# A change to a kernel

A Trainium2 kernel in raw Bass. Each change is traced through the code before it is run; then its result is given, and at the end why.

## The inputs

The reference program's inputs, by name, type and shape:

~~~text
x: float32 [16, 128, 256]
ctx_1024: float32 [16, 128, 256]
g_xattn: float32 [2]
g_ffn: float32 [2]
L0_xattn_Wq: float32 [256, 256]
L0_xattn_bq: float32 [256]
L0_xattn_Wk: float32 [256, 256]
L0_xattn_bk: float32 [256]
L0_xattn_Wv: float32 [256, 256]
L0_xattn_bv: float32 [256]
L0_xattn_Wo: float32 [256, 256]
L0_xattn_bo: float32 [256]
L0_ffn_shared_w1: float32 [512, 256]
L0_ffn_shared_w2: float32 [256, 512]
L0_ffn_expert_w1: float32 [8, 512, 256]
L0_ffn_expert_w2: float32 [8, 256, 512]
L0_ffn_router_w: float32 [8, 256]
L0_ffn_ln_gamma: float32 [256]
L0_ffn_ln_beta: float32 [256]
L1_xattn_gamma_media: float32 [256]
L1_xattn_beta_media: float32 [256]
L1_xattn_gamma_lat: float32 [256]
L1_xattn_beta_lat: float32 [256]
L1_xattn_Wq: float32 [256, 1024]
L1_xattn_bq: float32 [1024]
L1_xattn_Wkv: float32 [256, 2048]
L1_xattn_bkv: float32 [2048]
L1_xattn_Wo: float32 [1024, 256]
L1_xattn_bo: float32 [256]
L1_ffn_proj_w: float32 [8, 256]
L1_ffn_proj_b: float32 [8]
L1_ffn_expert_bias: float32 [8]
L1_ffn_fc1_w: float32 [8, 512, 256]
L1_ffn_fc1_b: float32 [8, 512]
L1_ffn_fc2_w: float32 [8, 256, 512]
L1_ffn_fc2_b: float32 [8, 256]
L1_ffn_sh1_w: float32 [1024, 256]
L1_ffn_sh1_b: float32 [1024]
L1_ffn_sh2_w: float32 [256, 1024]
L1_ffn_sh2_b: float32 [256]
~~~

## The kernel

This version passes the check below. Parts that the changes do not touch are left out, as marked.

~~~python
from contextlib import ExitStack
import concourse.bass as bass
from concourse import mybir
F32 = mybir.dt.float32
F32R = mybir.dt.float32r
BF16 = mybir.dt.bfloat16
I32 = mybir.dt.int32
U32 = mybir.dt.uint32
ALU = mybir.AluOpType
ACT = mybir.ActivationFunctionType
AX = mybir.AxisListType
P = 128
LN_EPS = 1e-5
PARTS3 = ((0, 0), (0, 1), (1, 0))
def at_least(eng, sem, value):
    if isinstance(value, int) and value <= 0:
        return
    eng.wait_ge(sem, value)
# ... lines 19 to 29 left out
    def step(self, ins):
        ins.then_inc(self.sem, 1)
        self.n += 1
        self.eng.wait_ge(self.sem, self.base + self.n)
def norm_length(twice):
    return 15 + (twice > 0)
def norm_step(dve, n, stats, mean, rstd, tmp, twice):
# ... lines 37 to 50 left out
        ins = dve.scalar_tensor_tensor(out=v[:, 0:twice], in0=a[:, 0:twice], scalar=LN_EPS, in1=v[:, 0:twice], op0=ALU.mult, op1=ALU.add)
# ... lines 52 to 62 left out
def norm_steps(dve, s, stats, mean, rstd, tmp, twice):
    for n in range(norm_length(twice)):
        s.step(norm_step(dve, n, stats, mean, rstd, tmp, twice))
def program(nc, A, out):
    NB, S, D = A["x"].shape
    assert S == P and D == 256
    KD = D // P
    ctx = ExitStack()
    def sb(name, shape, dt=F32, where=ctx, side="left"):
        return where.enter_context(nc.sbuf_tensor(name, shape, dt, side=side))
# ... lines 73 to 76 left out
    with ctx:
        x_sb = sb("x_sb", [P, NB, D])
        m1 = sorted_tokens(nc, A, NB, D)
        rows = sb("rows", [P, NB, D])
        ctx_sb = rows[:, :, 0:D]
        ident = sb("ident", [P, P])
        gates = sb("gates", [P, 4])
        mean, rstd, stats = sb("mean", [P, 2 * NB]), sb("rstd", [P, 2 * NB]), sb("stats", [P, 2 * NB, 6])
        nt2 = [sb(f"norm_tmp{i}", [P, 2 * NB]) for i in range(3)]
        (x_mean, c_mean), (x_rstd, c_rstd) = ((t[:, 0:NB], t[:, NB:2 * NB]) for t in (mean, rstd))
        x_stats, c_stats = stats[:, 0:NB, :], stats[:, NB:2 * NB, :]
        nt = [t[:, 0:NB] for t in nt2]
        g = dict(nc=nc, A=A, sb=sb, ps=ps, sem=sem, NB=NB, D=D, KD=KD, x_sb=x_sb, ctx_sb=ctx_sb, ident=ident,
                 gates=gates, x_mean=x_mean, x_rstd=x_rstd, c_mean=c_mean, c_rstd=c_rstd,
                 x_stats=x_stats, c_stats=c_stats, nt=nt)
        cleared = set()
        with ExitStack() as over, ExitStack() as ahead, ExitStack() as early:
            NE, F, _ = A["L0_ffn_expert_w1"].shape
            KF = F // P
            m0 = dict(w1t=sb("m0_w1t", [P, NE + 1, KD, F], F32R, early), w2t=sb("m0_w2t", [P, NE + 1, KF, D], F32R, early),
                      s1=sb("m0_s1", [P, NE + 1, KF], F32, early), s2=sb("m0_s2", [P, NE + 1, D], F32, early),
                      gamma=sb("m0_gamma", [P, KD], F32, early), beta=sb("m0_beta", [P, KD], F32, early),
                      router=sb("m0_router", [P, KD, NE], F32, early), zeros=sb("m0_zeros", [P, D], F32, early),
                      ones=sb("m0_ones", [P, P], F32, early), upper=sb("m0_upper", [P, P], F32, early),
                      xg=nc.dram_tensor("m0_sorted", ((NB + NE) * P, D), F32, kind="Internal").ap())
# ... lines 102 to 110 left out
        feed_forward_1(nc, A, sb, ps, sem, NB, D, KD, x_sb, ident, gates, x_stats, x_mean, x_rstd, nt, m1, m, out)
def attention_0(nc, A, sb, ps, sem, NB, D, KD, x_sb, ctx_sb, ident, gates, x_mean, x_rstd, c_mean, c_rstd,
                x_stats, c_stats, nt, m0, both):
    NH = 16
    HD = D // NH
    NG = 4
    NQK, NV = 3, 4
    NE, F = A["L0_ffn_expert_w1"].shape[:2]
    KF = F // P
    NHALF, NRAW = 2 * (NE + 1), 3
    w1t, w2t, s1, s2, ones, zeros, xg = (m0[n] for n in ("w1t", "w2t", "s1", "s2", "ones", "zeros", "xg"))
    with ExitStack() as c:
        W = {n: sb(f"a0_w{n}", [P, KD, D], F32, c) for n in "qkvo"}
        bqk = sb("a0_bqk", [P, 2, KD], F32, c)
        bv, bo = sb("a0_bv", [P, D], F32, c), sb("a0_bo", [P, D], F32, c)
# ... lines 126 to 130 left out
        ones2 = sb("a0_ones2", [P, 2, 2 * HD], F32, c)
# ... lines 132 to 135 left out
        bkm, mask = sb("a0_bkm", [P, KD, 2], F32, c), sb("a0_mask", [P, 2], F32, c)
        v2 = [sb(f"a0_v2{i}", [P, NH // 2, 4 * HD], F32, c) for i in range(NV)]
        nmax = sb("a0_nmax", [P, NG, NG], F32, c)
        nmw = sb("a0_nmw", [P, NG, 32], F32R, c)
        nmT = sb("a0_nmT", [P, P], F32R, c)
        pT = [sb(f"a0_pT{i}", [P, NG, NG, P], F32, c) for i in range(2)]
        rec = sb("a0_rec", [P, 2, P], F32, c)
        raw = [sb(f"t_raw{i}", [P, KF * D], F32, c) for i in range(NRAW)]
# ... lines 144 to 154 stand in the diff
        psX = ps("a0_psX", [P, 4, P], F32, c)
# ... lines 156 to 169 stand in the diff
        def half(h):
            e, w = divmod(h, 2)
            return (NE if e == 0 else e - 1), w, (KF, D) if w == 0 else (KD, F)
        def due(h):
            return 0 <= h < NHALF
        def second(h):
            return h // 2
        def there(i):
            return 0 <= i < NB
        with nc.Block() as block:
            @block.sync
            def _(sp):
# ... lines 182 to 218 stand in the diff
            def _(pool):
                pool.memset(ident[:], 0.0).then_inc(s["ident_zero"], 1)
                pool.iota(pidx[:], pattern=[[0, 1]], base=0, channel_multiplier=1).then_inc(s["pidx_done"], 1)
                pool.wait_ge(s["ident_zero"], 1)
                pool.affine_select(out=ident[:], in_=ident[:], compare_op=ALU.not_equal, fill=1.0, base=0,
                                   pattern=[[-1, P]], channel_multiplier=1).then_inc(s["ident_done"], 1)
                for b in range(NV):
                    pool.memset(v2[b][:], 0.0)
                pool.memset(nmw[:].bitcast(F32), 0.0)
                pool.memset(ones2[:, 0, 0:HD], 1.0)
                pool.memset(ones2[:, 0, HD:2 * HD], 0.0)
                pool.memset(ones2[:, 1, 0:HD], 0.0)
                pool.memset(ones2[:, 1, HD:2 * HD], 1.0).then_inc(s["zeroed"], 1)
                pool.memset(zeros[:], 0.0).then_inc(s["const_done"], 1)
                pool.memset(ones[:], 1.0).then_inc(s["const_done"], 1)
                pool.wait_ge(s["const_done"], 2)
                pool.affine_select(out=m0["upper"][:], in_=ones[:], compare_op=ALU.is_gt, fill=0.0, base=0,
                                   pattern=[[1, P]], channel_multiplier=-1).then_inc(s["const_done"], 1)
                def residual(i):
                    pool.wait_ge(s["xn_done"], i + 1)
                    if i == 0:
                        pool.wait_ge(s["bo_done"], 1)
                    pool.tensor_tensor(x_sb[:, i, :], x_sb[:, i, :], bo[:], ALU.add).then_inc(s["resid_done"], 1)
                def below(h):
                    e, w, (rows, width) = half(h)
                    pool.wait_ge(s["thr_done"], h + 1)
                    at_least(pool, s["tern_done"], h)
                    for n in range(rows):
# ... lines 247 to 282 stand in the diff
                    for m in range(2):
                        for par in range(2):
                            ins = act.activation(km[i % NQK][:, m, par, :], psQ[:, 1, m, :], ACT.Identity, bias=bkm[:, m, par:par + 1],
                                                 scale=mask[:, par:par + 1])
                    ins.then_inc(s["qk_out"], 1)
                def maxima(i):
                    act.wait_ge(s["nmt_done"], i + 1)
                    at_least(act, s["st_done"], 2 * i)
                    act.activation(nmT[:], psX[:, 0, :], ACT.Copy).then_inc(s["nmc_done"], 1)
# ... lines 292 to 298 left out
                def magnitudes(h):
                    e, w, (rows, width) = half(h)
                    act.wait_ge(raw_in[h % NRAW], h // NRAW * 16 + 16)
                    at_least(act, s["mag_done"], h - 1)
                    at_least(act, s["sum_done"], h)
                    for n in range(rows):
                        ins = act.activation(unused[:, n * width:(n + 1) * width], raw[h % NRAW][:, n * width:(n + 1) * width], ACT.Abs, accum_out=sums[h % 2][:, n:n + 1])
                    ins.then_inc(s["sum_done"], 1)
                def keep(h):
                    e, w, _ = half(h)
                    act.wait_ge(s["turned"], h + 1)
                    dst = w1t[:, e, :, :].rearrange("p k f -> p (k f)") if w == 0 else w2t[:, e, :, :].rearrange("p k f -> p (k f)")
                    act.activation(dst, psQ[:].rearrange("p a m t -> p (a m t)").bitcast(BF16), ACT.Copy).then_inc(s["kept"], 1)
# ... lines 312 to 347 stand in the diff
                dve.tensor_copy(pmod[:], pidx[:])
                k.step(dve.tensor_scalar(mask[:, 1:2], podd[:], 1.0 / HD, None, ALU.mult))
                k.step(dve.tensor_scalar(mask[:, 0:1], mask[:, 1:2], -1.0, 1.0, ALU.mult, ALU.add))
                for hl in range(2):
                    for g in range(NG):
                        ins = dve.tensor_scalar(pick[:, hl, g:g + 1], pmod[:], float(NG * hl + g), None, ALU.is_equal)
# ... lines 354 to 364 stand in the diff
                                      ALU.subtract, ALU.mult).then_inc(s["xn_done"], 1)
                def values(i):
# ... lines 367 to 372 stand in the diff
                        ins = dve.tensor_tensor(v2[i % NV][:, :, 3 * HD * par:3 * HD * par + HD],
                                                psV[:, 0, :].rearrange("p (n a d) -> p n a d", a=2, d=HD)[:, :, par, :],
                                                bv[:].rearrange("p (n a d) -> p n a d", a=2, d=HD)[:, :, par, :], ALU.add)
                    ins.then_inc(s["vs_done"], 1)
# ... lines 377 to 382 left out
                def split(i):
                    dve.wait_ge(s["max_done"], 2 * i + 2)
                    if i == 0:
                        dve.wait_ge(s["zeroed"], 1)
                    at_least(dve, s["nmt_done"], i)
                    dve.tensor_copy(nmw[:, :, 0:NG], nmax[:]).then_inc(s["nm_hi"], 1)
                    dve.wait_ge(s["nm_hi"], i + 1)
                    dve.tensor_tensor(nmw[:, :, NG:2 * NG], nmax[:], nmw[:, :, 0:NG].bitcast(F32), ALU.subtract).then_inc(s["nm_done"], 1)
                def heads_out(i):
                    dve.wait_ge(s["pv_done"], i + 1)
                    dve.reciprocal(rec[:], psO[:, 1, :, :]).then_inc(s["rec_done"], 1)
                    dve.wait_ge(s["rec_done"], i + 1)
                    at_least(dve, s["y_done"], i - 1)
                    dve.tensor_tensor(oT[i % 2][:], psO[:, 0, :, :], rec[:], ALU.mult).then_inc(s["o_done"], 1)
                def residual(i):
                    dve.wait_ge(s["y_done"], i + 1)
                    dve.wait_ge(s["resid_done"], i + 1)
                    dve.scalar_tensor_tensor(out=x_sb[:, i, :], in0=psV[:, 1, :], scalar=gates[:, 0:1],
                                             in1=x_sb[:, i, :], op0=ALU.mult, op1=ALU.add).then_inc(s["x_done"], 1)
                def statistics(i):
                    dve.wait_ge(s["x_done"], i + 1)
# ... lines 404 to 413 stand in the diff
                    dve.wait_ge(s["mag_done"], h + 1)
                    dve.tensor_scalar(thr[h % 2][:, 0:rows], mag, 0.5, None, ALU.mult)
                    dve.tensor_scalar(nthr[h % 2][:, 0:rows], mag, -0.5, None, ALU.mult).then_inc(s["thr_done"], 1)
                def signs(h):
                    e, w, (rows, width) = half(h)
                    dve.wait_ge(s["neg_done"], h + 1)
                    at_least(dve, s["turned"], h - 1)
                    for n in range(rows):
                        own = slice(n * width, (n + 1) * width)
# ... lines 423 to 430 stand in the diff
                    if there(t + 1):
                        values(t + 1)
# ... lines 433 to 456 stand in the diff
                steps(step)
            @block.tensor
            def _(pe):
# ... lines 460 to 471 stand in the diff
                    ins.then_inc(s["tx_done"], 1)
                def value(i):
                    pe.wait_ge(s["txc_done"], i + 1)
                    if i == 0:
                        pe.wait_ge(s["w_in0"], 48)
                    at_least(pe, s["vs_done"], i)
                    at_least(pe, s["x_done"], i - 4)
                    for a in range(KD):
                        ins = pe.matmul(psV[:, 0, :], xcT[i % 2][:, 2 + a, :], W["v"][:, a, :], start=(a == 0), stop=(a == KD - 1))
# ... lines 481 to 487 stand in the diff
                                ins = pe.matmul(psQ[:, w, m, :], W[key][:, a, m * P:(m + 1) * P], xcT[i % 2][:, 2 * w + a, :],
                                                start=(a == 0), stop=(a == KD - 1))
                    ins.then_inc(s["qk_done"], 1)
                def scores(i, ph, less, less_ph):
                    now, then = there(i), there(less)
                    b, lb = i % NQK, less % NQK
                    if now and ph == 0:
                        pe.wait_ge(s["qk_out"], i + 1)
                    if now:
                        at_least(pe, s["max_done"], 2 * i + ph)
                    if then and less_ph == 0:
                        pe.wait_ge(s["nmc_done"], less + 1)
# ... lines 500 to 503 left out
                    own, other = (2 * ph, 2 * ph + 1), (2 * less_ph, 2 * less_ph + 1)
                    for m in range(2):
# ... lines 506 to 508 left out
                        for g in (2 * m, 2 * m + 1) if then else ():
                            for r in other:
                                pe.matmul(psT[r % 2][:, g, :], km[lb][rows(r), m, g % 2, :], q[lb][rows(r), m, :],
                                          start=(g == 0), stop=False, skip_group_check=True)
                    if now:
                        ins.then_inc(s["s_done"], 1)
                    for g in range(NG) if then else ():
                        for r in other:
                            ins = pe.matmul(psT[r % 2][:, g, :], sel[32 * r:32 * r + 2 * NG, g, :], nmT[32 * r:32 * r + 2 * NG, :],
                                            start=False, stop=True, skip_group_check=True)
                    if then:
                        ins.then_inc(s["st_done"], 1)
# ... lines 521 to 527 stand in the diff
                    pe.wait_ge(s["vs_done"], i + 1)
# ... lines 529 to 542 stand in the diff
                    pe.wait_ge(s["vs_done"], min(i + 5, NB))
                    at_least(pe, s["x_done"], i)
                    if i == 0:
                        pe.wait_ge(s["w_in1"], 16)
                    for a in range(KD):
                        ins = pe.matmul(psV[:, 1, :], oT[i % 2][:, a, :], W["o"][:, a, :], start=(a == 0), stop=(a == KD - 1))
                    ins.then_inc(s["y_done"], 1)
# ... lines 550 to 556 stand in the diff
                    out_t = psQ[:].rearrange("p a m t -> p (a m t)").bitcast(BF16).rearrange("p (a t) -> p a t", t=P)
                    for a in range(width // P):
                        for n in range(rows):
# ... lines 560 to 577 stand in the diff
                    scores(t, 1, t - 1, 0)
                    if there(t + 2):
                        turn_in(t + 2)
                    if there(t - 3):
# ... lines 582 to 592 stand in the diff
    shift, turn = 1, 0
    while shift < n:
        dve.tensor_copy(b[:, 0:shift], a[:, 0:shift])
        s.step(dve.tensor_tensor(b[:, shift:n], a[:, shift:n], a[:, 0:n - shift], ALU.add))
# ... lines 597 to 600 left out
def mixture_0(nc, A, sb, ps, sem, NB, D, KD, x_sb, ctx_sb, ident, gates, x_mean, x_rstd, c_mean, c_rstd,
# ... lines 602 to 604 left out
    KF = F // P
    NT = NB + NE
    SH = NE
    w1t, w2t, s1, s2, gamma, beta, router, ones, upper, xg = (
# ... lines 609 to 613 left out
    NH = A["L1_xattn_bq"].shape[0] // P
    weights = dict(bq=sb("a1_bq", [P, NH], F32, over, "right"), bk=sb("a1_bk", [P, NH], F32, over, "right"),
                   bv=sb("a1_bv", [P, NH], F32, over, "right"), bo=sb("a1_bo", [P, D], F32, over, "right"),
                   gam=sb("a1_gam", [P, 2, D], F32, over, "right"), bet=sb("a1_bet", [P, 2, D], F32, over, "right"))
    with ExitStack() as c:
        owner = sb("m0_owner", [P, NT], I32, c)
        scattered = [sem(f"m0_scattered{i}") for i in range(2)]
        front_0(nc, sb, ps, sem, NB, NT, D, KD, KF, NE, x_sb, ident, gates, x_stats, x_mean, x_rstd, nt, NB - 3, n_sb,
                prob, pos, owner, w1t, w2t, s1, s2, gamma, beta, router, ones, upper, xg, scattered, cleared)
        weights.update(o=sb("a1_rawo", [P, A["L1_xattn_Wo"].shape[0] // P, D], F32, over, "right"))
        weights.update(q=sb("a1_rawq", [P, KD, A["L1_xattn_Wq"].shape[1]], F32, ahead, "right"),
                       kv=sb("a1_rawkv", [P, KD, A["L1_xattn_Wkv"].shape[1]], F32, ahead, "right"))
        loaded = {n: sem(f"a1w_{n}_in", ahead) for n in ("q", "kv", "o", "small")}
        expert_tiles(nc, sb, ps, sem, NB, NT, D, KD, KF, SH, s2, s1, w1t, w2t, gamma, beta, ident, owner,
                     xg, yg, scattered, A, weights, loaded)
    return dict(n_sb=n_sb, prob=prob, pos=pos, yg=yg, weights=weights, loaded=loaded)
def front_0(nc, sb, ps, sem, NB, NT, D, KD, KF, NE, x_sb, ident, gates, x_stats, x_mean, x_rstd, nt, normed_ahead, n_sb,
# ... lines 631 to 633 left out
    with ExitStack() as c:
# ... lines 635 to 649 left out
        after, nown = sb("r0_after", [P, NT, NE], F32, c), sb("r0_nown", [P, NT], F32, c)
# ... lines 651 to 661 left out
        with nc.Block() as block:
# ... lines 663 to 672 left out
            def _(pe):
                def turn(i):
# ... lines 675 to 679 left out
                    ins.then_inc(s["turned"], 1)
# ... lines 681 to 697 left out
                def down(i, b, first=False):
                    pe.wait_ge(s["g_lo"], i * NQ + NQ)
                    for j in range(2):
                        if not first:
                            pe.wait_ge(s["kept"], (i - 1) * 2 + j + 1)
# ... lines 703 to 735 left out
            def _(act):
                def stage_rows(i):
                    act.wait_ge(s["turned"], i + 1)
# ... lines 739 to 745 left out
                    act.activation(hT[0][:, :, pair(i), :], h[i % SLOTS][:], ACT.Copy).then_inc(s["h_hi"], 1)
                def silu(i, b, first=False):
# ... lines 748 to 755 left out
                    for q in range(NQ):
                        own = slice(2 * q, 2 * q + 2)
# ... lines 758 to 760 left out
                        act.activation(gs[b][0][:, own, :], g[b][:, own, :], ACT.Copy).then_inc(s["g_hi"], 1)
# ... lines 762 to 771 left out
            def _(dve):
# ... lines 773 to 829 left out
                def split(i, b, first=False):
                    for q in range(NQ):
                        own = slice(2 * q, 2 * q + 2)
                        dve.wait_ge(s["g_hi"], i * NQ + q + 1)
                        if not first and q == 0:
                            dve.wait_ge(s["down"], (i - 1) * 2)
                        dve.tensor_tensor(gs[b][1][:, own, :], g[b][:, own, :], gs[b][0][:, own, :].bitcast(F32), ALU.subtract)\
                           .then_inc(s["g_lo"], 1)
                def keep(i):
                    dve.wait_ge(s["added"], i)
                    for j in range(2):
                        dve.wait_ge(s["down"], i * 2 + j + 1)
                        dve.tensor_tensor(y[:, j, :], psY[j][:, 0, :], s2g[:], ALU.mult).then_inc(s["kept"], 1)
                    dve.wait_ge(s["kept"], i * 2 + 2)
                    dve.tensor_tensor(x_sb[:, bass.ds(i * 2, 2), :], x_sb[:, bass.ds(i * 2, 2), :], y, ALU.add).then_inc(s["added"], 1)
# ... lines 845 to 852 left out
                dve.tensor_scalar(s2g[:], s2[:, SH, :], gates[:, 2:3], None, ALU.mult).then_inc(s["s2g"], 1)
# ... lines 854 to 856 left out
                for j in range(2):
                    dve.tensor_tensor(y[:, j, :], psY[j][:, 0, :], s2g[:], ALU.mult).then_inc(s["kept"], 1)
# ... lines 859 to 870 left out
def expert_tiles(nc, sb, ps, sem, NB, NT, D, KD, KF, SH, s2, s1, w1t, w2t, gamma, beta, ident, owner,
                 xg, yg, scattered, A, weights, loaded):
    F = KF * P
    with ExitStack() as c:
        NIN = 4
# ... lines 876 to 888 left out
        x_in, y_out = [sem(f"e0_in{i}", c) for i in range(NIN)], [s["out0"], s["out1"]]
# ... lines 890 to 893 left out
        def there(j):
            return 0 <= j < NT
        with nc.Block() as block:
            @block.sync
            def _(sp):
# ... lines 899 to 906 left out
                def load_weights(n):
                    NI = A["L1_xattn_Wq"].shape[1]
                    if n < 2:
                        own = slice(n * NI, (n + 1) * NI)
# ... lines 911 to 916 left out
                def load_small():
                    NI = A["L1_xattn_Wq"].shape[1]
# ... lines 919 to 930 left out
                def step(t):
                    if there(t - LAG_OUT):
                        store(t - LAG_OUT)
                    if there(t + NIN - 1):
                        load(t + NIN - 1)
                    if t in (4, 8, 12, 16):
                        load_weights(t // 4 - 1)
                    if t == 18:
                        load_small()
# ... lines 940 to 972 left out
                def step(t):
                    if there(t):
                        turn(t)
                    if there(t - LAG_TURN2):
                        turn2(t - LAG_TURN2)
                    if there(t - LAG_UP):
                        up(t - LAG_UP)
                    if there(t - LAG_DOWN):
                        down(t - LAG_DOWN)
# ... lines 982 to 1005 left out
                def step(t):
                    if there(t):
                        scale(t)
                    if there(t - LAG_UP):
                        up_out(t - LAG_UP)
                    if there(t - LAG_TURN2):
                        silu(t - LAG_TURN2)
                steps(step)
            @block.vector
            def _(dve):
                def split(j):
                    b = j % 2
                    dve.wait_ge(s["scaled"], j + 1)
                    at_least(dve, s["up"], j - 1)
                    k = Steps(dve, s["steps"], j)
                    k.step(dve.tensor_copy(hs[b][0][:], h[b][:]))
                    dve.tensor_tensor(hs[b][1][:], h[b][:], hs[b][0][:].bitcast(F32), ALU.subtract).then_inc(s["split"], 1)
# ... lines 1023 to 1035 left out
                def step(t):
                    if there(t - LAG_OUT):
                        out(t - LAG_OUT)
                    if there(t - 1):
                        split(t - 1)
                    if there(t - LAG_TURN2 - 1):
                        split2(t - LAG_TURN2 - 1)
# ... lines 1043 to 1047 left out
def attention_1(nc, A, sb, ps, sem, NB, D, KD, x_sb, ctx_sb, ident, gates, x_mean, x_rstd, c_mean, c_rstd,
                x_stats, c_stats, nt, ahead, cleared, begun, m1, m):
    DH = 128
    NI = A["L1_xattn_Wq"].shape[1]
    NH = NI // DH
    PAIRS = NB // 2
    scale = float(DH) ** -0.5
    with ExitStack() as c:
        wq, wk = ([w[:, n, :].rearrange("p (k n) -> p k n", k=KD) for n in range(2)] for w in (m["w1"], m["w2"]))
        nw = [sb(f"a1_nw{n}", [P, KD, NH, D], F32R, c) for n in ("hi", "lo")]
        bq, bk, bv, bo, gam, bet = (begun["weights"][n] for n in "bq bk bv bo gam bet".split())
# ... lines 1059 to 1062 left out
        READY, SOON = 4, 8
# ... lines 1064 to 1080 left out
        with ExitStack() as r:
# ... lines 1082 to 1089 left out
            q_in, kv_in, o_in, small_in = (begun["loaded"][n] for n in ("q", "kv", "o", "small"))
# ... lines 1091 to 1156 left out
        for i in (1, 0):
            tok[i] = [sb(f"a1_tok{n}{i}", [P, 2, 2, D], F32R, c) for n in ("hi", "lo")]
            kvT[i] = [sb(f"a1_kvT{n}{i}", [P, KD, 2, 2, P], F32R, c) for n in ("hi", "lo")]
            if i == 1:
                pT = [[sb(f"a1_pT{n}{i}", [P, 2, 2, 2, P], F32R, c) for n in ("hi", "lo")] for i in range(2)]
# ... lines 1162 to 1191 left out
        with nc.Block() as block:
# ... lines 1193 to 1213 left out
            def _(pe):
# ... lines 1215 to 1268 left out
                def output(ch):
# ... lines 1270 to 1276 left out
                    for hh in range(2):
                        for f in range(KD):
                            for x, y in PARTS3:
                                first = j == 0 and b == 0 and hh == 0 and f == 0 and (x, y) == PARTS3[0]
                                last = j == NH // 2 - 1 and hh == 1 and f == KD - 1 and (x, y) == PARTS3[2]
# ... lines 1282 to 1393 left out
            def _(dve):
# ... lines 1395 to 1432 left out
                def residual(pair):
                    dve.wait_ge(s["y_done"], (pair + 1) * NH)
                    dve.wait_ge(s["resid"], 2 * pair + 2)
                    own = x_sb[:, 2 * pair:2 * pair + 2, :]
                    dve.scalar_tensor_tensor(out=own, in0=psY[:], scalar=gates[:, 1:2], in1=own,
                                             op0=ALU.mult, op1=ALU.add).then_inc(s["x_done"], 1)
# ... lines 1439 to 1443 left out
                def lower_weights(w):
                    dve.wait_ge(s["w_hi"], w + 1)
                    own = m["w1" if w == 0 else "w2"]
# ... lines 1447 to 1451 left out
                def entry_link(part, n):
                    own, done = (slice(READY, SOON), SOON - READY) if part == 0 else (slice(SOON, NB), NB - READY)
# ... lines 1454 to 1467 left out
                    dve.tensor_scalar(m["rows"][:, b, 0:D], x_sb[:, b, :], x_mean[:, b:b + 1], x_rstd[:, b:b + 1], ALU.subtract, ALU.mult)
# ... lines 1469 to 1527 left out
def feed_forward_1(nc, A, sb, ps, sem, NB, D, KD, x_sb, ident, gates, x_stats, x_mean, x_rstd, nt, m1, m, out):
# ... lines 1529 to 1531 left out
    PAIRS, NQ, KF, NT, HALF = NB // 2, KS // 2, F // P, CAP // P, CAP // 2
    NC, NG, NY = 2 * KF, 4, 4
    assert CAP % P == 0 and HALF <= 512 and KD * F == KF * D and NQ == NG
    rows_sb, b2s, ones, upper, b1, proj, pb, eb = (m[n] for n in ("rows", "b2s", "ones", "upper", "b1", "proj", "pb", "eb"))
    with ExitStack() as c:
        turned = sb("m1_turned", [P, 2 * KD * NB * P], F32R, c)
# ... lines 1538 to 1562 left out
        SETS, TILES = 2 * NB, NE * NT
# ... lines 1564 to 1579 left out
        psX = [ps(f"f1_psX{i}", [P, 4 * P], F32, c) for i in range(2)]
# ... lines 1581 to 1583 left out
        marks, tot, pre0, pre1, rank, hots, own = (sb(f"r1_{n}", [P, 2, NB, NE], F32, c)
                                                   for n in "marks tot pre0 pre1 rank hots own".split())
        kept, least = sb("r1_kept", [P, NB, NE], F32, c), sb("r1_least", [P, NB, NE], F32, c)
# ... lines 1587 to 1598 left out
        room, first = sb("r1_room", [P, NE], F32, c), sb("r1_first", [P, NE], F32, c)
# ... lines 1600 to 1605 left out
        LAST, SLOTS = NB - 2, 3
# ... lines 1607 to 1614 left out
        x_in = [[sem(f"f1_x_in{i}{t}", c) for t in range(NT)] for i in range(2)]
# ... lines 1616 to 1618 left out
        PG = NB // GROUPS
# ... lines 1620 to 1626 left out
        there = lambda e: 0 <= e < NE
        TURNS = [("u", 0), ("u", 1), ("x", 0), ("d", 0), ("u", 2), ("x", 1), ("d", 1), ("u", 3), ("u", 4), ("x", 2), ("d", 2),
# ... lines 1629 to 1632 left out
        CHUNKS = 4
# ... lines 1634 to 1908 left out
                def split(i, q):
                    dve.wait_ge(s["g_hi"], i * NQ + q + 1)
                    dve.tensor_tensor(gs[i % 2][1][:, 2 * q:2 * q + 2, :], g[q % 2], gs[i % 2][0][:, 2 * q:2 * q + 2, :].bitcast(F32),
                                      ALU.subtract).then_inc(s["g_lo"], 1)
                def keep(i, j):
                    n = 2 * i + j
                    dve.wait_ge(s["down"], n + 1)
                    dve.scalar_tensor_tensor(out=x_sb[:, n, :], in0=psY[j][:, 0, :], scalar=gates[:, 3:4], in1=x_sb[:, n, :],
                                             op0=ALU.mult, op1=ALU.add).then_inc(s["kept"], 1)
# ... lines 1918 to 2045 left out
                def spread(r):
                    for n in range(r * CHUNKS // 2, (r + 1) * CHUNKS // 2):
                        own = slice(n * SETS // CHUNKS, (n + 1) * SETS // CHUNKS)
                        dve.tensor_tensor(one_row[:, own, :], count_b[:].unsqueeze(1).to_broadcast([P, SETS // CHUNKS, P]),
                                          row_b[:, own].unsqueeze(2).to_broadcast([P, SETS // CHUNKS, P]), ALU.is_equal).then_inc(s["spread"], 1)
# ... lines 2051 to 2172 left out
    A = {k[3:]: nc.dram_tensor(k, v.shape, mybir.dt.from_np(v.dtype), kind="ExternalInput").ap() for k, v in arrays.items()}
# ... lines 2174 to 2176 left out
~~~

## The check

Each version is built for the chip and then run in the instruction-level simulator with its race detector on. The run must end, and the outputs must be finite and agree with the reference within bounds. A version can fail by a data race, a semaphore race, a deadlock, NaN or inf, wrong values, a read of memory that it has not written, or a refusal by the build. The simulator fills memory that was never written with NaN and refuses most reads of bytes that still belong to an earlier tile.

## Change 1, to the kernel above

~~~diff
--- before.py
+++ after.py
@@ -144,11 +144,10 @@
         identb = sb("t_identb", [P, P], BF16, c)
         unused = sb("t_unused", [P, KF * D], BF16, c)
         sums = [sb(f"t_sums{i}", [P, KF], F32, c) for i in range(2)]
-        mag2 = sb("t_mag2", [P, KD], F32, c)
+        mag2 = [sb(f"t_mag2{i}", [P, KD], F32, c) for i in range(2)]
         thr, nthr = ([sb(f"t_{n}{i}", [P, KF], F32, c) for i in range(2)] for n in ("thr", "nthr"))
         neg = sb("t_neg", [P, KF * D], BF16, c)
         tern = [sb(f"t_tern{i}", [P, KF * D], BF16, c) for i in range(2)]
-        diag = sb("t_diag", [P, KD, P], F32, c)
         oT = [sb(f"a0_oT{i}", [P, 2, P], F32, c) for i in range(2)]
         psS = [ps(f"a0_psS{j}", [P, NG, P], F32, c) for j in range(2)]
         psT = [ps(f"a0_psT{j}", [P, NG, P], F32, c) for j in range(2)]
@@ -156,14 +155,13 @@
         psQ = ps("a0_psQ", [P, 2, 2, P], F32, c)
         psO = ps("a0_psO", [P, 2, 2, P], F32, c)
         psV = ps("a0_psV", [P, 2, D], F32, c)
-        names = ("x_in0 x_in1 x_in2 c_in0 c_in1 w_in0 w_in1 small_in gates_done dve_steps ident_zero ident_done pidx_done "
+        names = ("x_in0 x_in1 x_in2 c_in0 c_in1 c_in2 bqk_in w_in0 w_in1 small_in gates_done dve_steps ident_zero ident_done pidx_done "
                  "bqk_done bo_done sel_done zeroed xn_done resid_done tx_done txc_done qk_done qk_out v_done vs_done "
                  "s_done max_done nm_hi nm_done nmt_done nmc_done st_done exp_done pv_done rec_done o_done y_done x_done "
-                 "const_done identb_done m0_in zero_out sum_done mag_done thr_done neg_done tern_done turned kept diag_done spread s2_done").split()
+                 "const_done identb_done m0_in zero_out sum_done mag_done thr_done neg_done tern_done turned kept spread s2_done").split()
         s = {n: sem(f"a0_{n}", c) for n in names}
         raw_in = [sem(f"t_raw_in{i}", c) for i in range(NRAW)]
         XPARTS = ((0, 2), (2, 6), (6, NB))
-        CFIRST = 2
         def steps(do):
             for t in range(-3, NB + 3):
                 do(t)
@@ -182,37 +180,40 @@
                 def load_x(n):
                     a, b = XPARTS[n]
                     sp.dma_start(x_sb[:, a:b, :], A["x"][a:b].rearrange("b p d -> p b d")).then_inc(s[f"x_in{n}"], 16)
+                def load_ctx(n):
+                    a, b = XPARTS[n]
+                    sp.dma_start(ctx_sb[:, a:b, :], A["ctx_1024"][a:b].rearrange("b p d -> p b d")).then_inc(s[f"c_in{n}"], 16)
                 def load_w(n, key):
                     sp.dma_start(W[n][:], A["L0_xattn_" + key].rearrange("(k p) n -> p k n", p=P)).then_inc(s["w_in0" if n != "o" else "w_in1"], 16)
-                load_x(0)
-                sp.dma_start(ctx_sb[:, 0:CFIRST, :], A["ctx_1024"][0:CFIRST].rearrange("b p d -> p b d")).then_inc(s["c_in0"], 16)
-                for n, key in (("v", "Wv"), ("q", "Wq"), ("k", "Wk")):
-                    load_w(n, key)
-                load_x(1)
-                sp.dma_start(ctx_sb[:, CFIRST:NB, :], A["ctx_1024"][CFIRST:NB].rearrange("b p d -> p b d")).then_inc(s["c_in1"], 16)
                 def load_raw(h):
                     e, w, (rows, _) = half(h)
                     at_least(sp, s["tern_done"], h - NRAW + 1)
                     src = A[("L0_ffn_shared_w1", "L0_ffn_shared_w2")[w]] if e == NE else A[("L0_ffn_expert_w1", "L0_ffn_expert_w2")[w]][e]
                     sp.dma_start(raw[h % NRAW][:].rearrange("p (t d) -> p t d", t=rows), src.rearrange("(t p) d -> p t d", p=P))\
                       .then_inc(raw_in[h % NRAW], 16)
+                load_x(0)
+                load_ctx(0)
+                for n, key in (("v", "Wv"), ("q", "Wq"), ("k", "Wk")):
+                    load_w(n, key)
                 load_raw(0)
+                load_raw(1)
+                load_x(1)
+                load_ctx(1)
+                load_raw(2)
                 load_x(2)
+                load_ctx(2)
                 load_w("o", "Wo")
-                load_raw(1)
-                load_raw(2)
                 with nc.allow_non_contiguous_dma(reason="a few hundred small parameters"):
                     for dst, src in ((m0["gamma"][:], A["L0_ffn_ln_gamma"].rearrange("(k p) -> p k", p=P)),
                                      (m0["beta"][:], A["L0_ffn_ln_beta"].rearrange("(k p) -> p k", p=P)),
                                      (m0["router"][:], A["router_T"].rearrange("(k p) e -> p k e", p=P))):
                         sp.dma_start(dst, src).then_inc(s["m0_in"], 16)
-                for t in range(-1, NB + 3):
-                    if t == 3:
+                for h in range(NRAW, NHALF):
+                    if h == 2 * NRAW:
                         sp.wait_ge(s["const_done"], 2)
                         sp.dma_start(xg.rearrange("(t p) d -> p t d", p=P), zeros[:].unsqueeze(1).to_broadcast([P, xg.shape[0] // P, D]))\
                           .then_inc(s["zero_out"], 16)
-                    if NRAW <= t + 3 < NHALF:
-                        load_raw(t + 3)
+                    load_raw(h)
                 sp.wait_ge(s["zero_out"], 16)
                 sp.wait_ge(s["m0_in"], 48)
             @block.gpsimd
@@ -247,36 +248,34 @@
                         own = slice(n * width, (n + 1) * width)
                         ins = pool.tensor_scalar(neg[:, own], raw[h % NRAW][:, own], nthr[h % 2][:, n:n + 1], None, ALU.is_lt)
                     ins.then_inc(s["neg_done"], 1)
-                    if w == 1:
-                        at_least(pool, s["spread"], second(h))
-                        for n in range(KD):
-                            ins = pool.tensor_tensor(diag[:, n, :], ident[:], mag2[:, n:n + 1].to_broadcast([P, P]), ALU.mult)
-                        ins.then_inc(s["diag_done"], 1)
                 def step(t):
-                    if due(t + 1):
-                        below(t + 1)
-                    if there(t + 3):
-                        residual(t + 3)
+                    if due(t + 2):
+                        below(t + 2)
+                    if there(t):
+                        residual(t)
                 steps(step)
             @block.scalar
             def _(act):
-                for dst, src in ((bqk[:, 0, :], A["L0_xattn_bq"].rearrange("(k p) -> p k", p=P)),
-                                 (bqk[:, 1, :], A["L0_xattn_bk"].rearrange("(k p) -> p k", p=P)),
-                                 (bv[:], A["L0_xattn_bv"].partition_broadcast(P)),
+                for n, key in enumerate(("bq", "bk")):
+                    with nc.allow_non_contiguous_dma(reason="a few hundred small parameters"):
+                        act.dma_start(bqk[:, n, :], A["L0_xattn_" + key].rearrange("(k p) -> p k", p=P)).then_inc(s["bqk_in"], 16)
+                for dst, src in ((bv[:], A["L0_xattn_bv"].partition_broadcast(P)),
                                  (bo[:], A["L0_xattn_bo"].partition_broadcast(P)),
                                  (gates[:, 0:2], A["g_xattn"].partition_broadcast(P)),
                                  (gates[:, 2:4], A["g_ffn"].partition_broadcast(P))):
                     with nc.allow_non_contiguous_dma(reason="a few hundred small parameters"):
                         act.dma_start(dst, src).then_inc(s["small_in"], 16)
-                act.wait_ge(s["small_in"], 96)
-                act.activation(gates[:], gates[:], ACT.Tanh).then_inc(s["gates_done"], 1)
-                act.wait_ge(s["bqk_done"], 1)
+                def gate():
+                    act.wait_ge(s["small_in"], 64)
+                    act.activation(gates[:], gates[:], ACT.Tanh).then_inc(s["gates_done"], 1)
                 def front(i):
                     act.wait_ge(s["tx_done"], i + 1)
                     at_least(act, s["qk_done"], i - 1)
                     act.activation(xcT[i % 2][:], psX[:], ACT.Copy).then_inc(s["txc_done"], 1)
                 def project(i):
                     act.wait_ge(s["qk_done"], i + 1)
+                    if i == 0:
+                        act.wait_ge(s["bqk_done"], 1)
                     at_least(act, s["st_done"], 2 * (i - NQK) + 2)
                     for m in range(2):
                         act.activation(q[i % NQK][:, m, :], psQ[:, 0, m, :], ACT.Identity, bias=bqk[:, 0, m:m + 1], scale=0.25)
@@ -312,36 +311,41 @@
                 def keep_scale(h):
                     e = half(h)[0]
                     act.wait_ge(s["spread"], second(h) + 1)
-                    act.activation(s2[:, e, :], psX[:, 0:2, :].rearrange("p a t -> p (a t)"), ACT.Copy).then_inc(s["s2_done"], 1)
+                    act.activation(s2[:, e, :], psX[:, 2:4, :].rearrange("p a t -> p (a t)"), ACT.Copy).then_inc(s["s2_done"], 1)
                 def step(t):
                     if there(t - 1):
                         maxima(t - 1)
+                    if due(t) and half(t)[1] == 1:
+                        keep_scale(t)
                     if there(t + 1):
                         project(t + 1)
                     if there(t - 1):
                         exps(t - 1, 0)
                     if there(t + 2):
                         front(t + 2)
-                    if due(t + 2):
-                        magnitudes(t + 2)
-                    if due(t):
-                        keep(t)
+                    if t == -2:
+                        gate()
+                    if due(t + 3):
+                        magnitudes(t + 3)
+                    if due(t + 1):
+                        keep(t + 1)
                     if there(t - 1):
                         exps(t - 1, 1)
-                    if due(t) and half(t)[1] == 1:
-                        keep_scale(t)
                 steps(step)
             @block.vector
             def _(dve):
                 k = Steps(dve, s["dve_steps"])
-                def entry(n):
+                def entry(n, part=None):
                     a, b = XPARTS[n]
-                    dve.wait_ge(s[f"x_in{n}"], 16)
-                    for j in range(a, b):
-                        ins = dve.bn_stats(x_stats[:, j, :], x_sb[:, j, :])
-                    k.step(ins)
-                    norm_steps(dve, k, x_stats[:, a:b, :], x_mean[:, a:b], x_rstd[:, a:b], [t[:, a:b] for t in nt], 0)
-                entry(0)
+                    if part in (None, 0):
+                        dve.wait_ge(s[f"x_in{n}"], 16)
+                        for j in range(a, b):
+                            ins = dve.bn_stats(x_stats[:, j, :], x_sb[:, j, :])
+                        k.step(ins)
+                    own = (x_stats[:, a:b, :], x_mean[:, a:b], x_rstd[:, a:b], [t[:, a:b] for t in nt], 0)
+                    first, last = {None: (0, norm_length(0)), 0: (0, 0), 1: (0, 8), 2: (8, norm_length(0))}[part]
+                    for m in range(first, last):
+                        k.step(norm_step(dve, m, *own))
                 dve.wait_ge(s["pidx_done"], 1)
                 dve.tensor_scalar(podd[:], pidx[:], HD, None, ALU.bitwise_and)
                 k.step(dve.tensor_scalar(pidx[:], pidx[:], 31, None, ALU.bitwise_and))
@@ -354,11 +358,12 @@
                 k.step(ins)
                 k.step(dve.tensor_tensor(pick[:, 0, :], pick[:, 0, :], pick[:, 1, :], ALU.add))
                 dve.tensor_copy(sel[:], pick[:, 0, :].unsqueeze(2).to_broadcast([P, NG, P])).then_inc(s["sel_done"], 1)
-                dve.wait_ge(s["gates_done"], 1)
-                for m in range(KD):
-                    dve.tensor_scalar(bkm[:, m, :], mask[:], bqk[:, 1, m:m + 1], None, ALU.mult)
-                dve.tensor_scalar(bqk[:, 0, :], bqk[:, 0, :], 0.25, None, ALU.mult).then_inc(s["bqk_done"], 1)
-                dve.tensor_scalar(bo[:], bo[:], gates[:, 0:1], None, ALU.mult).then_inc(s["bo_done"], 1)
+                entry(0)
+                def biases():
+                    dve.wait_ge(s["bqk_in"], 32)
+                    for m in range(KD):
+                        dve.tensor_scalar(bkm[:, m, :], mask[:], bqk[:, 1, m:m + 1], None, ALU.mult)
+                    dve.tensor_scalar(bqk[:, 0, :], bqk[:, 0, :], 0.25, None, ALU.mult).then_inc(s["bqk_done"], 1)
                 def normed(i):
                     at_least(dve, s["tx_done"], i - 1)
                     dve.tensor_scalar(xn[i % 2][:], x_sb[:, i, :], x_mean[:, i:i + 1], x_rstd[:, i:i + 1],
@@ -367,6 +372,7 @@
                     dve.wait_ge(s["v_done"], i + 1)
                     if i == 0:
                         dve.wait_ge(s["zeroed"], 1)
+                        dve.wait_ge(s["small_in"], 64)
                     at_least(dve, s["pv_done"], i - NV + 1)
                     halves = lambda ap: ap.rearrange("p n (a d) -> p n a d", d=HD)
                     for par in range(2):
@@ -404,10 +410,10 @@
                     dve.bn_stats(x_stats[:, i, :], x_sb[:, i, :])
                 def magnitudes(h):
                     e, w, (rows, width) = half(h)
-                    mag = s1[:, e, :] if w == 0 else mag2[:]
+                    mag = s1[:, e, :] if w == 0 else mag2[second(h) % 2][:]
                     dve.wait_ge(s["sum_done"], h + 1)
                     if w == 1:
-                        at_least(dve, s["diag_done"], second(h))
+                        at_least(dve, s["spread"], second(h) - 1)
                     at_least(dve, s["neg_done"], h - 1)
                     at_least(dve, s["tern_done"], h - 1)
                     dve.tensor_scalar(mag, sums[h % 2][:, 0:rows], 1.0 / width, 1e-5, ALU.mult, ALU.max).then_inc(s["mag_done"], 1)
@@ -423,8 +429,6 @@
                         ins = dve.scalar_tensor_tensor(out=tern[h % 2][:, own], in0=raw[h % NRAW][:, own], scalar=thr[h % 2][:, n:n + 1],
                                                        in1=neg[:, own], op0=ALU.is_gt, op1=ALU.subtract)
                     ins.then_inc(s["tern_done"], 1)
-                dve.wait_ge(s["ident_done"], 1)
-                dve.tensor_copy(identb[:], ident[:]).then_inc(s["identb_done"], 1)
                 def step(t):
                     if there(t):
                         maximum(t, 0)
@@ -433,24 +437,32 @@
                     if there(t + 3):
                         normed(t + 3)
                     if t == -3:
+                        biases()
+                        dve.wait_ge(s["ident_done"], 1)
+                        dve.tensor_copy(identb[:], ident[:]).then_inc(s["identb_done"], 1)
                         entry(1)
                     if there(t):
                         maximum(t, 1)
                         split(t)
+                    if due(t + 2):
+                        signs(t + 2)
+                    if t == -1:
+                        dve.wait_ge(s["gates_done"], 1)
+                        dve.tensor_scalar(bo[:], bo[:], gates[:, 0:1], None, ALU.mult).then_inc(s["bo_done"], 1)
+                    if 0 <= t < 3:
+                        entry(2, t)
+                    if NB <= t < NB + 2:
+                        if t == NB:
+                            k.step(dve.bn_stats(c_stats[:, NB - 1, :], ctx_sb[:, NB - 1, :]))
+                        for n in range((t - NB) * 8, (t - NB + 1) * 8):
+                            k.step(norm_step(dve, n, *both))
                     if there(t - 3):
                         residual(t - 3)
                     if there(t - 2):
                         heads_out(t - 2)
-                    if due(t + 1):
-                        signs(t + 1)
-                    if due(t + 2):
-                        magnitudes(t + 2)
-                    if t == 0:
-                        entry(2)
-                    if t > NB:
-                        for n in range((t - NB - 1) * 8, min((t - NB) * 8, norm_length(1))):
-                            k.step(norm_step(dve, n, *both))
-                    if there(t - 1):
+                    if due(t + 3):
+                        magnitudes(t + 3)
+                    if there(t - 1) and t < NB:
                         dve.bn_stats(c_stats[:, t - 1, :], ctx_sb[:, t - 1, :])
                     if there(t - 3):
                         statistics(t - 3)
@@ -460,12 +472,12 @@
                 rows = lambda r: slice(32 * r, 32 * r + 32)
                 def turn_in(i):
                     pe.wait_ge(s["xn_done"], i + 1)
-                    if i == 0:
-                        pe.wait_ge(s["c_in0"], 16)
-                    if i == CFIRST:
-                        pe.wait_ge(s["c_in1"], 16)
+                    for n, (a, b) in enumerate(XPARTS):
+                        if i == a:
+                            pe.wait_ge(s[f"c_in{n}"], 16)
                     at_least(pe, s["txc_done"], i)
                     at_least(pe, s["nmc_done"], i - 2)
+                    at_least(pe, s["s2_done"], (i - 1) // 2)
                     for n, src in enumerate((xn[i % 2], ctx_sb[:, i, :])):
                         for a in range(KD):
                             ins = pe.transpose(psX[:, 2 * n + a, :], src[:, a * P:(a + 1) * P], ident[:])
@@ -481,7 +493,7 @@
                     ins.then_inc(s["v_done"], 1)
                 def project(i):
                     at_least(pe, s["qk_out"], i)
-                    at_least(pe, s["kept"], min(i - 1, NHALF))
+                    at_least(pe, s["kept"], min(i, NHALF))
                     for w, key in enumerate("qk"):
                         for m in range(2):
                             for a in range(KD):
@@ -521,7 +533,6 @@
                 def turn_maxima(i):
                     pe.wait_ge(s["nm_done"], i + 1)
                     at_least(pe, s["txc_done"], min(i + 3, NB))
-                    at_least(pe, s["s2_done"], second(min(i + 1, NHALF)))
                     pe.transpose(psX[:, 0, :], nmw[:].rearrange("p a b -> p (a b)").bitcast(F32), ident[:]).then_inc(s["nmt_done"], 1)
                 def weigh(i):
                     pe.wait_ge(s["exp_done"], 2 * i + 2)
@@ -529,14 +540,16 @@
                     at_least(pe, s["o_done"], i)
                     if i == 0:
                         pe.wait_ge(s["zeroed"], 1)
-                    for m in range(2):
-                        for par in range(2):
-                            for part in range(2):
-                                for r in range(NG):
-                                    n = 8 * m + 2 * r + par
-                                    own = v2[i % NV][:, n // 2, 2 * HD * par:2 * HD * (par + 1)] if part == 0 else ones2[:, par, :]
-                                    ins = pe.matmul(psO[rows(r), part, m, :], own, pT[i % 2][:, r, 2 * m + par, :],
-                                                    start=(m == 0 and par == 0 and part == 0), stop=(par == 1), skip_group_check=True)
+                    both = pT[i % 2][:].rearrange("p r (m a) t -> p r a m t", a=2)
+                    for par in range(2):
+                        for m in range(2):
+                            for r in range(NG):
+                                n = 8 * m + 2 * r + par
+                                pe.matmul(psO[rows(r), 0, m, :], v2[i % NV][:, n // 2, 2 * HD * par:2 * HD * (par + 1)], pT[i % 2][:, r, 2 * m + par, :],
+                                          start=(m == 0 and par == 0), stop=(par == 1), skip_group_check=True)
+                        for r in range(NG):
+                            ins = pe.matmul(psO[rows(r), 1, :, :], ones2[:, par, :], both[:, r, par, :, :],
+                                            start=False, stop=(par == 1), skip_group_check=True)
                     ins.then_inc(s["pv_done"], 1)
                 def output(i):
                     pe.wait_ge(s["o_done"], i + 1)
@@ -550,7 +563,7 @@
                 def turn_half(h):
                     e, w, (rows, width) = half(h)
                     pe.wait_ge(s["tern_done"], h + 1)
-                    pe.wait_ge(s["qk_out"], min(h + 2, NB))
+                    pe.wait_ge(s["qk_out"], min(h + 1, NB))
                     if h == 0:
                         pe.wait_ge(s["identb_done"], 1)
                     at_least(pe, s["kept"], h)
@@ -560,18 +573,18 @@
                             ins = pe.transpose(out_t[:, a * rows + n, :], tern[h % 2][:, n * width + a * P:n * width + (a + 1) * P], identb[:])
                     ins.then_inc(s["turned"], 1)
                 def spread(h):
-                    pe.wait_ge(s["diag_done"], second(h) + 1)
-                    pe.wait_ge(s["txc_done"], min(h + 3, NB))
-                    at_least(pe, s["nmc_done"], min(h, NB))
+                    pe.wait_ge(s["mag_done"], h + 1)
+                    pe.wait_ge(s["txc_done"], min(h + 2, NB))
                     at_least(pe, s["s2_done"], second(h))
                     for n in range(KD):
-                        ins = pe.matmul(psX[:, n, :], ones[:], diag[:, n, :], start=True, stop=True)
+                        ins = pe.transpose(psX[:, 2 + n, :], mag2[second(h) % 2][:, n:n + 1].to_broadcast([P, P]), ident[:])
                     ins.then_inc(s["spread"], 1)
                 pe.wait_ge(s["ident_done"], 1)
-                pe.wait_ge(s["const_done"], 2)
                 def step(t):
                     if there(t - 1):
                         turn_maxima(t - 1)
+                    if due(t) and half(t)[1] == 1:
+                        spread(t)
                     if there(t + 1):
                         value(t + 1)
                         project(t + 1)
@@ -582,11 +595,9 @@
                         output(t - 3)
                     if there(t - 2):
                         weigh(t - 2)
-                    if due(t):
-                        turn_half(t)
+                    if due(t + 1):
+                        turn_half(t + 1)
                     scores(t + 1, 0, t - 1, 1)
-                    if due(t) and half(t)[1] == 1:
-                        spread(t)
                 steps(step)
 def prefix_steps(dve, s, src, bufs, n):
     a, b = src, bufs[0]
~~~

### Trace

1. Inventory, in diff order.
 - `mag2` becomes two buffers; `diag` and `diag_done` go; `c_in2` and `bqk_in` arrive.
 - The SP queue reorders its loads; `load_ctx` follows `XPARTS`.
 - Pool loses the `diag` product; `below` moves to `t + 2` and `residual` to `t`.
 - ACT: `bqk` DMAs get their own semaphore, `gate()` runs at t = -2, `keep_scale` reads `psX[:, 2:4, :]` and moves early, `magnitudes` and `keep` move one step earlier.
 - DVE: `entry` gets parts, `biases()` and the `bo` scaling move, the final norm moves to t = NB, `signs` and `magnitudes` move.
 - PE: `turn_in` gains `s2_done`, `project` waits for `kept` i, `turn_maxima` loses `s2_done`, `weigh` is regrouped, `turn_half` moves, and `spread` becomes transposes into `psX[:, 2 + n, :]` with a new position and new waits.

2. Loads. `load_raw(0..2)` has `tern_done` thresholds -2..0, so no wait. `load_raw(3)` waits for `tern_done` 1, which is `signs(0)` at DVE step -2. `signs` follows `neg_done`, which follows `thr_done`, `mag_done` and `sum_done`, so all readers of `raw[0]` are finished. PE waits for `c_in0`, `c_in1`, `c_in2` at i = 0, 2, 6, matching the parts. Closed.

3. Parameters. `biases()` waits for `bqk_in` 32, two DMAs of 16. ACT `project(0)` waits for `bqk_done`, which is incremented after the two `bkm` writes too. `bv` is covered by `dve.wait_ge(s["small_in"], 64)`, four DMAs. `gate()` waits for 64 at t = -2; DVE waits for `gates_done` at t = -1; Pool reads `bo` in `residual(0)` after `bo_done`. No cycle.

4. Does `entry(2, t)` finish before `normed(6)`? At t = 0 come the `bn_stats`, at t = 1 norm steps 0..7, at t = 2 steps 8..14. `normed(t + 3)` reaches i = 6 at t = 3. `entry(1)` at t = -3 precedes `normed(2)` at t = -1. `statistics` starts at t = 3, when entry 2 no longer reads `x_stats`. Closed.

5. The final norm. `c_stats` blocks 0..NB-2 are written at t = 1..NB-1, block NB-1 at t = NB under `k.step`, whose wait also follows the earlier DVE writes. Steps 0..7 run at NB and 8..15 at NB+1, 16 in all. `statistics` has then covered x blocks 0..NB-4, which is NB-3 blocks, and `front_0` is given `NB - 3`. The contents of `both` are left out; the count agrees.

6. Ternary pipeline, h = 0: ACT and DVE `magnitudes(0)` at -3, Pool `below(0)` and DVE `signs(0)` at -2, `turn_half(0)` and `keep(0)` at -1. In the middle, t = 4: `signs(6)` waits for `turned` 5, given by `turn_half(4)` at PE step 3. `project(5)` waits for `kept` 5, which is `keep(4)` at ACT step 3. `turn_half(5)` waits for `qk_out` 6, after `project(5)`. The `psQ` bank stays serial between PE and ACT. `mag2[second % 2]` is rewritten after `spread` second(h) - 1, exactly its previous reader. Closed.

7. `weigh`. Could the `ones2` matmuls with `start=False` add to stale data? For each r the par = 0, m = 0 matmul has `start=True` and clears the whole bank on its quadrant, as the Trainium skill's PSUM page states. The m = 1 and denominator matmuls at par = 0 then overwrite, and par = 1 adds. `both[:, r, par, :, :]` is [128, 2, 128], matching `psO[rows(r), 1, :, :]`. Closed.

8. `spread` values. The transpose of `mag2[...][:, n:n + 1].to_broadcast([P, P])` puts mag2[j] in column j on every partition, as the ones × diag product did. `mag_done` h + 1 orders the read. Columns 2 and 3 match `keep_scale`. Values are sound.

9. `spread` ordering. `psX` is [P, 4, P] fp32: 2048 bytes, one bank on all four quadrants. At PE step t with t odd the queue holds:
 - `turn_maxima(t - 1)`: writes `psX[:, 0, :]`, `.then_inc(s["nmt_done"], 1)`, giving t.
 - `spread(t)`: `pe.wait_ge(s["mag_done"], h + 1)`, `pe.wait_ge(s["txc_done"], min(h + 2, NB))`, `at_least(pe, s["s2_done"], second(h))`, then two writes to `psX[:, 2:4]`.
 ACT at step t starts with `maxima(t - 1)`: `act.wait_ge(s["nmt_done"], i + 1)`, then `act.activation(nmT[:], psX[:, 0, :], ACT.Copy).then_inc(s["nmc_done"], 1)`.
 Is anything in `spread` waiting for that read?

10. Take t = 1. `mag_done` 2 comes from DVE step -2. `txc_done` 3 comes from `front(2)` in ACT step 0, before `maxima(0)` in ACT step 1. `s2_done` 0 is no wait. So once `turn_maxima(0)` completes, ACT may read bank `psX` while PE writes columns 2 and 3 of it. At t = 5: `mag_done` 6 is DVE step 2, `txc_done` 7 is `front(6)` in ACT step 4, `s2_done` 2 is `keep_scale(3)` in ACT step 3; `maxima(4)` is in ACT step 5, after all of them. The removed `at_least(pe, s["nmc_done"], min(h, NB))` was the ordering line.

11. Do disjoint columns excuse it? The Trainium skill's PSUM page says a TensorE write and a ScalarE read on one bank and quadrant collide even at disjoint columns. The kernel itself orders bank mates: `value` writes `psV[:, 0, :]` yet waits for `x_done` i - 4, whose reader uses `psV[:, 1, :]`; `output` waits for `vs_done` `min(i + 5, NB)` although its columns differ. Those waits serve only the bank. The suspicion stands.

12. Is the collision likely in time? `spread` directly follows `turn_maxima` on PE with its old waits normally met, and ACT starts on the same completion. The windows meet on every odd step from 1 up, unless ACT is late in reaching `maxima`; even then no edge separates them.

13. Remaining `psX` edges. `turn_in(t + 2)` waits for `s2_done` (t + 1) // 2, which for odd t is second(t) + 1, and for `nmc_done` t: closed. `turn_maxima` lost its `s2_done` wait; where `turn_in` exists, that wait on the previous step covers it. Once `turn_in` has run out, no printed `turn_maxima` line waits for the last `keep_scale` directly, a weaker spot of the same kind.

14. Deadlock: ACT `keep_scale(t)` needs PE `spread(t)`, which needs only ACT work of step t - 1 or earlier. No cycle.

15. Ranking. Values, counts and the load order hold. The first fault expected is the PE write of `spread(1)` to `psX` columns 2 and 3 against the ACT read of `psX[:, 0, :]` in `maxima(0)`, one bank with no order between them. The end-of-loop `turn_maxima` case ranks behind it. The forecast is a data race by PSUM bank conflict; the doubt left is whether the detector counts disjoint columns.

Verdict before the run: it fails with a data race (chance of passing: 24 in 100).

### Result

The version failed with a data race.

~~~text
PsumBankConflict: PSUM bank conflict (core 0): Activation READ(a0_psX) and the earlier PE WRITE(a0_psX) both use PSUM bank 4, partitions 0-31, and nothing orders them: the earlier instruction is PE instruction #63 and engine Activation is only synchronized with PE instructions through #61.
Prior Instruction I-1713 :  PE Matmult out=[dt.float32@a0_psX_set+384:[[512, 128], [1, 128]]] in=[dt.float32@ident_set:[[128, 128], [1, 128]], dt.float32@t_mag20_set+1:[[2, 128], [0, 128]]] start_tensor_calc=True stop_tensor_calc=True is_transpose=True tile_size=(128, 128) tile_position=(0, 0)  update:S[a0_spread]++1
Current Instruction I-303 : ACT Activation wait:S[a0_nmt_done]>=1 out=[dt.float32r@a0_nmT_set:[[128, 128], [1, 128]]] in=[dt.float32@a0_psX_set:[[512, 128], [1, 128]], 0, 1, 0] func=ActivationFunctionType.Copy  update:S[a0_nmc_done]++1
~~~

## Trying a fix

Steps 9 and 10 found this: PE #63 is the second transpose of `spread(1)`, at `a0_psX_set+384`; ACT I-303 is `maxima(0)`, synchronized only through #61, `turn_maxima(0)`. `spread(h)` must again wait for `nmc_done` `min(h, NB)`, the read of the last `turn_maxima` before it.

~~~diff
--- before.py
+++ after.py
@@ -576,4 +576,5 @@
                     pe.wait_ge(s["mag_done"], h + 1)
                     pe.wait_ge(s["txc_done"], min(h + 2, NB))
+                    at_least(pe, s["nmc_done"], min(h, NB))
                     at_least(pe, s["s2_done"], second(h))
                     for n in range(KD):
~~~

At step t the wait asks for `nmc_done` t, given by `maxima(t - 1)`, which stands before `keep_scale(t)` on ACT and needs no `spread(t)`; so no cycle arises. Past the last block the count stops at NB. The transposes and their early place stay. The risks are the last `turn_maxima`, likely ordered through an `exp_done` wait in the left-out lines of `scores`, and the uncapped `s2_done` count in `turn_in`, which rests on NB and NE. Chance of passing: 83 in 100.

The patched version passed the check.

The run confirms that the restored wait clears the conflict and brings no deadlock at the check's NB and NE, but the patched version was not run on a chip. The patch cures the fault and gives up the overlap of `spread` with `maxima`'s copy. The forecast's `exp_done` wait is a guess at left-out lines; if neither it nor another left-out line gives the order, and a `keep_scale(NB - 1)` runs, the last `turn_maxima` needs an `s2_done` wait.

## Why change 1 failed

Two engines that touch one PSUM bank and quadrant at once conflict, even at different columns: the message applies this rule, and the Trainium skill's PSUM page gives it.

Before the change at least two lines gave the order. `spread(t)` stood at the end of the step, after `scores(t, 1, t - 1, 0)` had waited for `nmc_done` t, and `spread` had its own `nmc_done` wait. The change moved the call and dropped the wait.

By the PSUM page, a chip that overlaps the two raises `PSUM_COLLISION`, and the read mostly gets wrong data.

The trace in hindsight. The forecast was right. Steps 9 to 11 decided it. The result settles the doubt about disjoint columns, since the write begins at offset 384 and the read at offset 0.

Step 12 is false in "on every odd step from 1 up": `spread` needs `due(t)` and `maxima` needs `there(t - 1)`, so the odd steps end at the smaller of NHALF - 1 and NB.

Step 10 is false in calling the removed wait the ordering line: at the old place of `spread` the `nmc_done` wait in `scores` gave the same order, so the fault needed the move as well as the dropped wait.

Step 13's second spot, `turn_maxima` after the last `keep_scale`, is unchanged in the patched version. It would need a `keep_scale(NB - 1)`, hence NB even and NHALF at least NB. By the printed shapes NB is 16 and NHALF is 18, so `keep_scale(NB - 1)` runs; no printed line closes the spot, and since the simulator passed the patched version, a left-out line closes it, likely the `exp_done` wait in `scores`. Step 5 rested on the left-out contents of `both`.

To carry over. To carry over: when a wait is dropped or a PE write is moved behind the instruction whose semaphore releases another engine's PSUM read, check that every later write to that bank and quadrant, at any column, is ordered with that read: after it, by its own wait, by an earlier wait in the same queue or by a chain of waits through other engines, or before it, by a wait for that write at or ahead of the read in the reading engine's queue.
